# A change to a kernel

A Trainium2 kernel in raw Bass. Each change is traced through the code before it is run; then its result is given, and at the end why.

## The inputs

From the reference program:

~~~python
kernel_name = 'mk_prb_d1_jaxref_r4_f2f730'
~~~

The reference program's inputs, by name, type and shape:

~~~text
L0_attn_x: float32 [16, 512, 256]
L0_attn_Wq: float32 [256, 256]
L0_attn_Wk: float32 [256, 256]
L0_attn_Wv: float32 [256, 256]
L0_attn_Wo: float32 [256, 256]
L0_ffn_router_w: float32 [32, 256]
L0_ffn_router_bias: float32 [32]
L0_ffn_gate_w: float32 [32, 128, 256]
L0_ffn_up_w: float32 [32, 128, 256]
L0_ffn_down_w: float32 [32, 256, 128]
L0_ffn_sgate_w: float32 [512, 256]
L0_ffn_sup_w: float32 [512, 256]
L0_ffn_sdown_w: float32 [256, 512]
~~~

## The kernel

This version passes the check below. Parts that the changes do not touch are left out, as marked.

~~~python
from contextlib import ExitStack
import numpy as np
import concourse.bass as bass
from concourse import mybir
F32 = mybir.dt.float32
BF16 = mybir.dt.bfloat16
I32 = mybir.dt.int32
U32 = mybir.dt.uint32
ALU = mybir.AluOpType
ACT = mybir.ActivationFunctionType
AX = mybir.AxisListType
P = 128
BATCH, SEQ, D = 16, 512, 256
NT = SEQ // P
KC = D // P
NH, DH = 16, 16
NG, GH = 4, 4
E, TOPK, HE, HS = 32, 4, 128, 512
NM = HS // P
TOKENS = BATCH * SEQ
NPART = 3
Q_PART = [0, 0, 0, 1, 1, 2]
K_PART = [0, 1, 2, 0, 1, 0]
NSTACK = len(Q_PART)
KROWS = NSTACK * DH
MROWS = KROWS + NPART
# ... lines 27 to 35 left out
MAX_UNITS = [(0, 0, 4, 4), (1, 0, 4, 2), (2, 0, 2, 1), (2, 2, 2, 1), (3, 0, 2, 1), (3, 2, 2, 1)]
NU1 = len(MAX_UNITS)
NU2 = GH + 1
# ... lines 39 to 108 stand in the diff
    table = nc.dram_tensor("table", (TABLE, 2), I32, kind="Internal").ap()
    y_dram = nc.dram_tensor("y_dram", (TOKENS * TOPK, D), F32, kind="Internal").ap()
    ctx = ExitStack()
    with ctx:
        def sb(name, shape, dt=F32, where=None):
            return (where or ctx).enter_context(nc.sbuf_tensor(name, shape, dt))
        def sem(name):
            return ctx.enter_context(nc.semaphore(name))
# ... lines 117 to 119 left out
        counts = sb("counts", [P, E])
        ps_g = [ctx.enter_context(nc.psum_tensor(f"ps_g{i}", [P, 512], F32)) for i in range(3)]
        ps_u = [ctx.enter_context(nc.psum_tensor(f"ps_u{i}", [P, 2, 512], F32)) for i in range(2)]
# ... lines 123 to 127 left out
def phase_a(nc, sb_, sem, ident, identb, iota_e, counts, ps_g, ps_u, ps_av, x, wqkvr, wo, wgu_s, wd_s, bias,
            rope_cos, rope_sin, values, sum_dram, table):
    stack = ExitStack()
    with stack:
# ... lines 132 to 136 left out
        w_d = sb("w_d", [P, NM, D])
# ... lines 138 to 142 left out
        before = sb("before", [P, P], BF16)
# ... lines 144 to 151 left out
        xn = sb("xn", [P, NT, D])
        xn_t = sb("xn_t", [P, KC, SEQ])
# ... lines 154 to 158 left out
        q_t = sb("q_t", [P, NPART, KC, SEQ], BF16)
        k_t = sb("k_t", [P, NPART, KC, SEQ], BF16)
        v_new = sb("v_new", [P, NT, D])
        logits = sb("logits", [P, NT, E])
        q_st = sb("q_st", [P, NH, SEQ], BF16)
# ... lines 164 to 168 left out
        neg_t = sb("neg_t", [NPART * GH, 2, SEQ], BF16)
        probs = [sb(f"probs{i}", [P, NU2, 1024]) for i in range(2)]
        av = sb("av", [P, SEQ])
        rden = sb("rden", [P, NT, GH])
        attn = sb("attn", [P, NT, D])
        attn_t = sb("attn_t", [P, KC, SEQ])
        th = sb("th", [P, 2, SEQ])
        gth = sb("gth", [P, SEQ])
        hid = sb("hid", [P, NM, SEQ])
# ... lines 178 to 192 left out
        slotf = sb("slotf", [P, NT * TOPK])
        slot = sb("slot", [P, NT * TOPK], I32)
        dest_f = sb("dest_f", [P, NT * TOPK])
        entry = sb("entry", [P, NT * TOPK, 2], I32)
# ... lines 197 to 203 stand in the diff
        scattered = sem("scattered")
        xn_ready, parts_ready, v_placed = sem("xn_ready"), sem("parts_ready"), sem("v_placed")
        v_ready = sem("v_ready")
        passed_pool, passed_dve, passed_sp = sem("passed_pool"), sem("passed_dve"), sem("passed_sp")
        neg_parts, tanh_done, av_out, exps, chosen_ready = \
            sem("neg_parts"), sem("tanh_done"), sem("av_out"), sem("exps"), sem("chosen_ready")
        pe = {n: sem("pe_" + n) for n in ("xT", "qk", "vr", "qT", "kT", "gate", "up", "s1", "negT", "s2", "av", "avT",
                                          "aT", "sum", "rank")}
        dve_front, dve_chain, pool_chain, ex_ready, rope1 = \
            sem("dve_front"), sem("dve_chain"), sem("pool_chain"), sem("ex_ready"), sem("rope1")
        STACK_DMAS = NSTACK * 2
        SCATTERS = 2 * 16 * NT * TOPK
        def done(name, b, k):
            return b * TIMES[name] + k + 1
# ... lines 218 to 234 stand in the diff
            def link(self, b, ins, apart=False):
                ins.then_inc(self.s, 1)
                self.k = self.k % self.per + 1
                self.eng.wait_ge(self.s, b * self.per + self.k)
                if apart:
                    hold(self.eng, self.passed)
            def closed(self):
                assert self.k == self.per, (self.k, self.per)
        @block.sync
        def _(sp):
            sp.dma_start(w_qkvr[:, :, :], wqkvr.rearrange("(c p) n -> p c n", p=P)).then_inc(weights, 16)
            sp.dma_start(cos[:, :, :], rope_cos.rearrange("(t p) c -> p t c", p=P)).then_inc(weights, 16)
            sp.dma_start(sin[:, :, :], rope_sin.rearrange("(t p) c -> p t c", p=P)).then_inc(weights, 16)
            sp.dma_start(bias_bc[:, :], bias.partition_broadcast(P)).then_inc(weights, 16)
            sp.dma_start(w_gu[:, :, :], wgu_s.rearrange("(c p) n -> p c n", p=P)).then_inc(weights, 16)
            sp.dma_start(w_d[:, :, :], wd_s.rearrange("(c p) n -> p c n", p=P)).then_inc(weights, 16)
            sp.dma_start(w_o[:, :, :], wo.rearrange("(c p) n -> p c n", p=P)).then_inc(weights, 16)
            def tokens(dram, b):
                return dram[bass.ds(b * SEQ, SEQ), :].rearrange("(t p) d -> p t d", p=P)
            def stack_rows(nb, step, env):
                sp.wait_ge(S["q_t"], done("q_t", nb, NT - 1))
                sp.wait_ge(S["k_t"], done("k_t", nb, NT - 1))
                for c in range(KC):
                    if not env[3]:
                        sp.wait_ge(pe["s2"], nb * NG * NU2 - (KC - 1 - c) * 2 * NU2)
                    for dst, src, which in ((q_st, q_t, Q_PART), (k_st, k_t, K_PART)):
                        for s in range(NSTACK):
                            sp.dma_start(dst[DH * s:DH * (s + 1), 8 * c:8 * c + 8, :],
                                         src[:, which[s], c, :]
                                         ).then_inc(stacked[c], 16)
# ... lines 265 to 271 stand in the diff
                    if env[0].get((("xT", 0), 0)):
                        x_load(b + 1)
# ... lines 274 to 282 stand in the diff
                    sp.dma_start(tokens(sum_dram, b), osum[:, :, :]).then_inc(sum_out, 16)
            sp.dma_start(xin[:, :, :], tokens(x, 0)).then_inc(x_in, 16)
            sp.wait_ge(inited, 1)
# ... lines 286 to 292 stand in the diff
            blank = probs[0][:, :, :].rearrange("p u n -> p (u n)")[:, 0:2 * TABLE // P].bitcast(I32)
            chain = Chain(pool, pool_chain, 4 * NT, passed_pool)
            made = [0]
# ... lines 296 to 327 left out
            def qkv(nb, step, env):
                t = step[1]
                pool.wait_ge(S["rope"], done("rope", nb, t))
                chain.link(nb, pool.tensor_tensor(rqk[:], rp1[:, t % 2, :], rp2[:, t % 2, :], ALU.add))
                if not (env[3] and t < 2):
                    pool.wait_ge(pe["kT"], NT * nb + t - 1)
                hold(pool, passed_pool)
                chain.link(nb, pool.tensor_copy(parts[:, t % 2, 0, :], rqk[:]))
                pool.wait_ge(parts_ready, NT * nb + t)
                chain.link(nb, pool.tensor_tensor(rres[:], rqk[:], parts[:, t % 2, 0, :], ALU.subtract), apart=True)
                chain.link(nb, pool.tensor_copy(parts[:, t % 2, 1, :], rres[:]))
                pool.tensor_tensor(parts[:, t % 2, 2, :], rres[:], parts[:, t % 2, 1, :],
                                   ALU.subtract).then_inc(parts_ready, 1)
# ... lines 341 to 363 stand in the diff
            def xT(nb, step, env):
                t, bank = step[1], env[0][step, 0][0]
                act.wait_ge(pe["xT"], NT * nb + t + 1)
                if t == 0 and not env[3]:
                    act.wait_ge(pe["up"], NM * nb)
                nc.scalar.activation(xn_t[:, :, t * P:(t + 1) * P],
# ... lines 370 to 376 stand in the diff
                    if not env[3]:
                        act.wait_ge(chosen_ready, nb)
                nc.scalar.activation(v_new[:, t, :], ps_g[bank][:, 0:D], ACT.Copy).then_inc(v_ready, 1)
                nc.scalar.activation(logits[:, t, :], ps_g[bank][:, D:D + E], ACT.Copy).then_inc(S["logits"], 1)
            def partsT(nb, step, env):
                t = step[1]
                for k, (dst, p_, n) in enumerate(((q_t, "qT", "q_t"), (k_t, "kT", "k_t"))):
                    bank = env[0][step, k][0]
                    act.wait_ge(pe[p_], NT * nb + t + 1)
                    if t == 0 and k == 0:
                        for c in range(KC):
                            act.wait_ge(stacked[c], 16 * STACK_DMAS * nb)
                    nc.scalar.activation(
# ... lines 390 to 396 stand in the diff
                    act.wait_ge(S["hidden"], done("hidden", b, m - 2))
                else:
# ... lines 399 to 415 stand in the diff
                _, g, u = step
                act.wait_ge(pe["s2"], NG * NU2 * b + NU2 * g + u + 1)
                if u == 0:
                    act.wait_ge(pe["av"], NG * b + (g - 1 if g >= 2 else 0))
                nc.scalar.activation(probs[g % 2][:, u, :], ps_u[env[1][step][0]][:, :, :].rearrange("p a n -> p (a n)"),
                                     ACT.Exp, scale=SCALE).then_inc(S["probs"], 1)
            def out_av(b, step, env):
                g = step[1]
                act.wait_ge(pe["av"], NG * b + g + 1)
                act.wait_ge(pe["avT"], NG * b + g)
                nc.scalar.activation(av[:, :], ps_av[:, :], ACT.Copy).then_inc(av_out, 1)
            def aT(b, step, env):
                p_, bank = step[1], env[0][step, 0][0]
                act.wait_ge(pe["aT"], 2 * b + p_ + 1)
                act.wait_ge(pe["sum"], 2 * b)
# ... lines 431 to 447 stand in the diff
                    ins = nc.vector.bn_stats(stats[:, t, :], xin[:, t, :])
                front.link(nb, ins, apart=True)
                for t in range(NT):
# ... lines 451 to 468 stand in the diff
                                            ALU.mult).then_inc(xn_ready, 1)
            def qkv(nb, step, env):
                t, bank = step[1], env[0][step, 0][0]
                dve.wait_ge(pe["qk"], NT * nb + t + 1)
                if not (env[3] and t < 2):
                    dve.wait_ge(parts_ready, NT * nb + t - 1)
                def halves(a):
                    return a.rearrange("p (g s c) -> p g s c", g=2 * KC, s=2)
                nc.vector.tensor_tensor(rp1[:, t % 2, :].rearrange("p (g c) -> p g c", c=P),
                                        ps_g[bank][:, :].rearrange("p (g c) -> p g c", c=P),
                                        cos[:, t:t + 1, :].broadcast_to([P, 2 * KC, P]), ALU.mult).then_inc(rope1, 1)
                nc.vector.tensor_tensor(halves(rp2[:, t % 2, :]), halves(ps_g[bank][:, :])[:, :, ::-1, :],
                                        sin[:, t:t + 1, :].rearrange("p o (s c) -> p o s c", s=2
                                                                     ).broadcast_to([P, 2 * KC, 2, P // 2]), ALU.mult
# ... lines 483 to 497 stand in the diff
                i, h0, nh, per_bank = MAX_UNITS[u]
                ps = ps_u[env[1][step][0]]
                n = (i + 1) * P
                if u == 0:
                    dve.wait_ge(neg_parts, NG * b + max(0, g - 1))
                dve.wait_ge(pe["s1"], NG * NU1 * b + NU1 * g + u + 1)
# ... lines 504 to 507 left out
                nc.vector.tensor_reduce(neg[:, g % 2, i, h0:h0 + nh], src, AX.X, ALU.max, negate=True
                                        ).then_inc(S["row_max"], 1)
            def negsplit(b, step, env):
# ... lines 511 to 520 left out
            def avT(b, step, env):
                g, bank = step[1], env[0][step, 0][0]
                ps = ps_g[bank][:, :].rearrange("p (t h c) -> p t h c", t=NT, c=2 * DH)
                dve.wait_ge(pe["avT"], NG * b + g + 1)
                dve.wait_ge(pe["aT"], 2 * b)
                dve.wait_ge(S["attn"], NG * b + g)
                back.link(b, nc.vector.reciprocal(rden[:], ps[:, :, :, DH]))
                nc.vector.tensor_tensor(
                    attn[:, :, g * GH * DH:(g + 1) * GH * DH].rearrange("p t (h c) -> p t h c", c=DH),
# ... lines 530 to 536 stand in the diff
                    dve.wait_ge(sum_out, 16 * b)
                nc.vector.tensor_tensor(osum[:, 2 * p_:2 * p_ + 2, :],
                                        ps_u[u][:, p_, :].rearrange("p (t n) -> p t n", t=2),
                                        xres[:, 2 * p_:2 * p_ + 2, :], ALU.add).then_inc(S["sums"], 1)
            def route(b, step, env):
                dve.wait_ge(S["logits"], done("logits", b, NT - 1))
                dve.wait_ge(exps, b)
# ... lines 544 to 546 left out
                    ins = nc.vector.max(top_v[:, t, :], lg[:, t, :])
                back.link(b, ins, apart=True)
                for t in range(NT):
# ... lines 550 to 556 stand in the diff
                    top_f[:].rearrange("p t (j o) -> p (t j) o", o=1).broadcast_to([P, NT * TOPK, E]), ALU.is_equal))
                dve.wait_ge(pe["rank"], b)
                with nc.allow_low_precision(reason="zeros and ones are exact"):
                    nc.vector.tensor_reduce(chosen[:], onehot[:].rearrange("p t j e -> p t e j"), AX.X, ALU.add
                                            ).then_inc(chosen_ready, 1)
                top1 = top_v[:, :, 0:1]
# ... lines 563 to 572 stand in the diff
                def bc(a):
                    return a.rearrange("p (t o) -> p t o", o=1).broadcast_to([P, NT, TOPK])
                back.link(b, nc.vector.tensor_tensor(pr4[:], exo[:, :, E:E + TOPK], bc(zs[:, 1, :]), ALU.mult))
                back.link(b, nc.vector.tensor_reduce(zs[:, 2, :], pr4[:], AX.X, ALU.add))
                back.link(b, nc.vector.tensor_scalar(zs[:, 2, :], zs[:, 2, :], 1e-12, None, ALU.max))
# ... lines 578 to 588 stand in the diff
                back.link(b, ins)
                back.link(b, nc.vector.tensor_reduce(slotf[:], onehot[:].rearrange("p t j e -> p (t j) e"), AX.X,
# ... lines 591 to 602 stand in the diff
            def bank_of(step, k, env):
# ... lines 604 to 627 stand in the diff
                ps = bank_of(step, 0, env)
                pe_.wait_ge(xn_ready, NT * nb + t + 1)
# ... lines 630 to 644 stand in the diff
                for k, name in enumerate(("qT", "kT")):
                    ps = bank_of(step, k, env)[:, :].bitcast(BF16)
                    for a in range(NPART * KC):
                        lo = D * k + P * (a % KC)
# ... lines 649 to 663 stand in the diff
                ps = unit_of(step, env)
                if u == 0 and g % 2 == 0:
                    pe_.wait_ge(stacked[g // 2], 16 * STACK_DMAS * (b + 1))
# ... lines 667 to 676 left out
                ins.then_inc(pe["s1"], 1)
            def negT(b, step, env):
                g = step[1]
                ps = bank_of(step, 0, env)[:, :].bitcast(BF16)
                pe_.wait_ge(neg_parts, NG * b + g + 1)
                for t in range(NT):
                    ins = nc.tensor.transpose(ps[0:NPART * GH, t * P:(t + 1) * P],
                                              neg_p[:, g % 2, t, :, :].rearrange("p a h -> p (a h)"), identb[:])
                ins.then_inc(pe["negT"], 1)
            def s2(b, step, env):
# ... lines 687 to 693 stand in the diff
                else:
                    pieces = [(j // 2, (j % 2) * 2 * P, 2, GH * g + j) for j in range(GH)]
                    masks = [(0, 2 * P, 2), (1, 2 * P, 2)]
# ... lines 697 to 711 left out
            def av_(b, step, env):
# ... lines 713 to 718 left out
                for kt in range(NT):
                    n = SEQ - kt * P
                    for j in range(GH):
                        if kt == 2:
                            rhs = pr[:, GH, j * 2 * P:j * 2 * P + n]
                        else:
                            lo = {0: 0, 1: SEQ, 3: SEQ + 3 * P}[kt]
                            rhs = pr[:, j, lo:lo + n]
                        ins = nc.tensor.matmul(ps_av[2 * DH * j:2 * DH * (j + 1), kt * P:SEQ],
                                               v_pad[:, kt, GH * g + j, :], rhs, start=(kt == 0), stop=(kt == NT - 1),
                                               skip_group_check=True)
                ins.then_inc(pe["av"], 1)
            def avT(b, step, env):
                g = step[1]
                ps = bank_of(step, 0, env)
                pe_.wait_ge(av_out, NG * b + g + 1)
                for t in range(NT):
                    ins = nc.tensor.transpose(ps[:, t * P:(t + 1) * P], av[:, t * P:(t + 1) * P], ident[:])
                ins.then_inc(pe["avT"], 1)
            def aT(b, step, env):
                p_ = step[1]
                ps = bank_of(step, 0, env)
                pe_.wait_ge(S["attn"], done("attn", b, NG - 1))
                for t in range(2):
                    for c in range(KC):
                        lo = (t * KC + c) * P
# ... lines 745 to 760 stand in the diff
                        ins = nc.tensor.matmul(ps[:, p_, (t % 2) * D:(t % 2 + 1) * D], attn_t[:, c, t * P:(t + 1) * P],
                                               w_o[:, c, :], start=False, stop=(c == KC - 1), skip_group_check=True)
                ins.then_inc(pe["sum"], 1)
            def rank(b, step, env):
                ps = bank_of(step, 0, env)
                pe_.wait_ge(chosen_ready, b + 1)
                ch = chosen[:].rearrange("p t e -> p (t e)")
                nc.tensor.matmul(ps[:, 0:NT * E], before[:], ch, start=True, stop=False, skip_group_check=True)
                for k in range(1, NT):
                    nc.tensor.matmul(ps[:, k * E:NT * E], ones[:], ch[:, 0:(NT - k) * E], start=False, stop=False,
                                     skip_group_check=True)
                for k in range(NT):
                    ins = nc.tensor.matmul(ps[:, NT * E:(NT + 1) * E], ones[:], ch[:, k * E:(k + 1) * E], start=False,
                                           stop=(k == NT - 1), skip_group_check=True)
# ... lines 775 to 781 stand in the diff
    stack = ExitStack()
    with stack:
# ... lines 784 to 786 left out
        w_d = sb("we_d", [P, E, D])
# ... lines 788 to 814 left out
        ws, plan, plan_pe, ready = sem("ws"), sem("plan"), sem("plan_pe"), sem("ready")
# ... lines 816 to 838 left out
        def _(sp):
            sp.wait_ge(filled, 16 * E)
            sp.wait_ge(ready, 1)
            def stage(n, k, first):
                if k % 4:
                    return
                _, places = nc.values_load_multi_w_load_instructions(
# ... lines 846 to 1000 left out
            def link(ins):
                n_[0] += 1
                ins.then_inc(dchain, 1)
                dve.wait_ge(dchain, n_[0])
# ... lines 1005 to 1064 left out
    stack = ExitStack()
# ... lines 1066 to 1147 left out
~~~

## The check

Each version is built for the chip and then run in the instruction-level simulator with its race detector on. The run must end, and the outputs must be finite and agree with the reference within bounds. A version can fail by a data race, a semaphore race, a deadlock, NaN or inf, wrong values, a read of memory that it has not written, or a refusal by the build. The simulator fills memory that was never written with NaN and refuses most reads of bytes that still belong to an earlier tile.

## Change 1, to the kernel above

~~~diff
--- before.py
+++ after.py
@@ -39,70 +39,55 @@
 def hold(eng, passed):
     eng.sem_inc(passed, 1)
 def attention_steps(with_next):
-    s = [("ffn", 0), ("ffn", 1)]
-    s += [("s1", 0, 0), ("s1", 0, 1), ("route",), ("s1", 0, 2), ("ffn", 2), ("s1", 0, 3), ("s1", 0, 4), ("s1", 0, 5),
-          ("negsplit", 0)]
-    s += [("ffn", 3), ("negT", 0), ("s1", 1, 0), ("s1", 1, 1), ("rank",)]
-    if with_next:
-        s += [("ln",)]
-    nxt = {1: [], 2: [], 3: [], 4: []}
-    if with_next:
-        nxt = {1: [("xT", 0), ("xT", 1), ("xT", 2), ("xT", 3)],
-               2: [("qkv", 0), ("qkv", 1)], 3: [("partsT", 0), ("qkv", 2)],
-               4: [("partsT", 1), ("qkv", 3)]}
+    def nxt(*steps):
+        return list(steps) if with_next else []
+    s = [("route",), ("gate", 0), ("s1", 0, 0), ("up", 0), ("s1", 0, 1), ("gate", 1), ("exps",), ("s1", 0, 2), ("up", 1),
+         ("rank",), ("s1", 0, 3), ("rankA",), ("gate", 2), ("s1", 0, 4), ("up", 2), ("s1", 0, 5), ("negsplit", 0)]
+    fill = {
+        1: [[("up", 3), ("rankB",)], [("copy",)] + nxt(("lnA",)), nxt(("lnB",)) + [("rankC",)], [("scat", 0)] + nxt(("lnC",)),
+            nxt(("xT", 0), ("xT", 1), ("xT", 2), ("xT", 3)), nxt(("qk", 0)), nxt(("vr", 0))],
+        2: [[("av", 0)], nxt(("qk", 1)), [("avT", 0)] + nxt(("vr", 1)), [("scat", 1)], nxt(("qk", 2)), nxt(("vr", 2)),
+            nxt(("partsT", 0))],
+        3: [[("av", 1)], nxt(("qk", 3)), [("avT", 1)] + nxt(("vr", 3)), [], nxt(("partsT", 1)), [],
+            nxt(("partsT", 2))],
+    }
     for g in range(1, NG):
-        if g > 1:
-            s += [("s1", g, 0), ("negT", g - 1), ("s1", g, 1)]
-        fill = list(nxt[g])
+        f = fill[g]
+        if g == 1:
+            s += [("gate", 3)]
+        s += [("negT", g - 1), ("s1", g, 0)] + f[0] + [("s1", g, 1)] + f[1]
         for u in range(2, NU1):
-            s += [("s1", g, u)]
-            if u == 3 and fill:
-                s += [fill.pop(0)]
-            s += [("s2", g - 1, u - 2)]
-            if u == 2 and g > 1:
-                s += [("av", g - 2)]
-            if u == 4 and fill:
-                s += [fill.pop(0)]
-            if u == 4 and g > 1:
-                s += [("avT", g - 2)]
-        s += [("negsplit", g), ("s2", g - 1, 4)] + fill
-    s += nxt[4][:1]
-    s += [("negT", NG - 1), ("av", NG - 2)] + nxt[4][1:] + [("s2", NG - 1, 0), ("s2", NG - 1, 1), ("avT", NG - 2),
-          ("s2", NG - 1, 2), ("s2", NG - 1, 3), ("s2", NG - 1, 4)]
-    if with_next:
-        s += [("partsT", 2)]
-    s += [("av", NG - 1), ("down",)]
-    if with_next:
-        s += [("partsT", 3), ("stack",)]
-    s += [("avT", NG - 1), ("aT", 0), ("aT", 1), ("oproj", 0), ("oproj", 1)]
+            s += [("s1", g, u), ("s2", g - 1, u - 2)] + f[u]
+        s += [("negsplit", g), ("s2", g - 1, 4)] + f[6]
+    s += [("av", 2), ("negT", 3)] + nxt(("partsT", 3), ("stack",)) + [("scat", 2), ("scat", 3), ("down", 0), ("s2", 3, 0), ("avT", 2),
+          ("s2", 3, 1), ("s2", 3, 2), ("s2", 3, 3), ("s2", 3, 4), ("down", 1), ("av", 3), ("down", 2), ("avT", 3), ("down", 3),
+          ("aT", 0), ("aT", 1), ("oproj", 0), ("oproj", 1)]
     return s
-FIRST_STEPS = [("ln",)] + [("xT", t) for t in range(NT)] + [("qkv", 0), ("qkv", 1)] + \
-    [("partsT", 0), ("qkv", 2), ("partsT", 1), ("qkv", 3), ("partsT", 2), ("partsT", 3), ("stack",)]
-BANKS_OF = {"ffn": ("hidden", "hidden"), "negT": ("neg_t",), "avT": ("attn",), "xT": ("xn_t",), "qkv": ("rope", "logits"),
-            "partsT": ("q_t", "k_t"), "aT": ("attn_t",), "rank": ("slots",)}
-NEXT_STEPS = ("ln", "xT", "qkv", "partsT", "stack")
+FIRST_STEPS = [("lnA",), ("lnB",), ("lnC",)] + [("xT", t) for t in range(NT)] + \
+    [("qk", 0), ("vr", 0), ("qk", 1), ("vr", 1), ("partsT", 0), ("qk", 2), ("vr", 2), ("partsT", 1), ("qk", 3),
+     ("vr", 3), ("partsT", 2), ("partsT", 3), ("stack",)]
+BANKS_OF = {"gate": ("hidden",), "up": ("hidden",), "negT": ("neg_t",), "avT": ("attn",), "xT": ("xn_t",), "qk": ("rope",),
+            "vr": ("logits",), "partsT": ("q_t", "k_t"), "aT": ("attn_t",), "rank": ("ranked",)}
+NEXT_STEPS = ("lnA", "lnB", "lnC", "xT", "qk", "vr", "partsT", "stack")
 TIMES = {"hidden": NM, "neg_t": NG, "attn": NG, "xn_t": NT, "rope": NT, "logits": NT, "q_t": NT, "k_t": NT,
-         "attn_t": 2, "slots": 1, "row_max": NG * NU1, "probs": NG * NU2, "sums": 2}
-def bank_plan(steps, nbanks=3):
-    plan, last, seen, n = {}, [None] * nbanks, {}, 0
+         "attn_t": 2, "ranked": 1, "row_max": NG * NU1, "probs": NG * NU2, "sums": 2}
+def plans(steps, last_banks, last_units):
+    banks, units, last_banks, last_units = {}, {}, list(last_banks), list(last_units)
+    nb = nu = 0
     for step in steps:
+        idx, ahead = step[1] if len(step) > 1 else 0, int(step[0] in NEXT_STEPS)
         for k, name in enumerate(BANKS_OF.get(step[0], ())):
-            b = n % nbanks
-            n += 1
-            plan[step, k] = (b, last[b])
-            idx = step[1] if len(step) > 1 else 0
-            last[b] = (name, idx, step[0] in NEXT_STEPS)
-    return plan
-def unit_plan(steps):
-    plan, last, n = {}, [None, None], 0
-    for step in steps:
-        if step[0] in ("s1", "s2", "down"):
-            u = n % 2
-            n += 1
-            plan[step] = (u, last[u])
-            last[u] = {"s1": lambda: ("row_max", step[1] * NU1 + step[2]), "s2": lambda: ("probs", step[1] * NU2 + step[2]),
-                       "down": lambda: ("sums", 1)}[step[0]]()
-    return plan
+            banks[step, k] = (nb, last_banks[nb])
+            last_banks[nb] = (name, idx, ahead)
+            nb = (nb + 1) % len(last_banks)
+        if step[0] in ("s1", "s2") or step == ("down", 0):
+            units[step] = (nu, last_units[nu])
+            last_units[nu] = {"s1": ("row_max", idx * NU1 + step[-1], 0), "s2": ("probs", idx * NU2 + step[-1], 0),
+                              "down": ("sums", 1, 0)}[step[0]]
+            nu = (nu + 1) % len(last_units)
+    return banks, units, last_banks, last_units
+def one_later(last):
+    return [u and (u[0], u[1], u[2] - 1) for u in last]
 def block_kernel(nc, x, wqkvr, wo, wgu_s, wd_s, bias, wgu_e, wd_e, rope_cos, rope_sin, out):
     values = nc.dram_tensor("values", (E * REGION, D), F32, kind="Internal").ap()
     sum_dram = nc.dram_tensor("sum_dram", (TOKENS, D), F32, kind="Internal").ap()
@@ -197,7 +182,7 @@
         xs = sb("xs", [P, NT, D])
         S = {n: sem(n) for n in TIMES}
         consts, weights, inited, table_set = sem("consts"), sem("weights"), sem("inited"), sem("table_set")
-        copied = sem("copied")
+        xs_ready, slots = sem("xs_ready"), sem("slots")
         x_in, x_res, sum_out = sem("x_in"), sem("x_res"), sem("sum_out")
         stacked = [sem("stacked0"), sem("stacked1")]
         neg_rows = [sem("neg_rows0"), sem("neg_rows1")]
@@ -218,17 +203,19 @@
         block = stack.enter_context(nc.Block())
         body = attention_steps(True)
         tail = attention_steps(False)
-        def run(eng, handlers, per=None):
-            def steps(order, b, nb, first):
-                bp, up = bank_plan(order), unit_plan(order)
+        def run(eng, handlers):
+            def steps(order, b, nb, first, last_banks, last_units):
+                bp, up, lb, lu = plans(order, last_banks, last_units)
                 for step in order:
                     if step[0] in handlers:
                         handlers[step[0]](nb if step[0] in NEXT_STEPS else b, step, (bp, up, b, first))
-            steps(FIRST_STEPS, 0, 0, True)
-            steps(body, 0, 1, False)
+                return lb, lu
+            lb, lu = steps(FIRST_STEPS, 0, 0, True, [None] * 3, [None] * 2)
+            lb, lu = steps(body, 0, 1, False, one_later(lb), lu)
+            lb, lu = one_later(lb), one_later(lu)
             with eng.Fori(1, BATCH - 1) as b:
-                steps(body, b, b + 1, False)
-            steps(tail, BATCH - 1, None, False)
+                assert (lb, lu) == tuple(map(one_later, steps(body, b, b + 1, False, lb, lu)))
+            steps(tail, BATCH - 1, None, False, lb, lu)
         class Chain:
             def __init__(self, eng, s, per, passed):
                 self.eng, self.s, self.per, self.passed, self.k = eng, s, per, passed, 0
@@ -265,7 +252,7 @@
             def x_load(nb):
                 sp.wait_ge(xn_ready, NT * nb)
                 sp.dma_start(xin[:, :, :], tokens(x, nb)).then_inc(x_in, 16)
-            def ffn(b, step, env):
+            def gate(b, step, env):
                 if step[1] == 0:
                     sp.wait_ge(S["sums"], 2 * b)
                     sp.dma_start(xres[:, :, :], tokens(x, b)).then_inc(x_res, 16)
@@ -274,9 +261,8 @@
             def neg_store(b, step, env):
                 g = step[1]
                 sp.wait_ge(S["neg_t"], done("neg_t", b, g))
-                for p_ in range(NPART):
-                    sp.dma_start(q_st[KROWS + p_:KROWS + p_ + 1, GH * g:GH * g + GH, :],
-                                 neg_t[GH * p_:GH * p_ + GH, g % 2, :]).then_inc(neg_rows[g % 2], 16)
+                sp.dma_start(q_st[KROWS:MROWS, GH * g:GH * g + GH, :],
+                             neg_t[:, g % 2, :]).then_inc(neg_rows[g % 2], 16)
             def store(b, step, env):
                 if step[1] == 1:
                     sp.wait_ge(S["sums"], 2 * b + 2)
@@ -286,7 +272,7 @@
             sp.dma_start(table.rearrange("(p r) c -> p (r c)", p=P),
                          probs[0][:, :, :].rearrange("p u n -> p (u n)")[:, 0:2 * TABLE // P].bitcast(I32)
                          ).then_inc(table_set, 16)
-            run(sp, {"stack": stack_rows, "ffn": ffn, "negT": neg_store, "oproj": store})
+            run(sp, {"stack": stack_rows, "gate": gate, "negT": neg_store, "oproj": store})
             sp.wait_ge(sum_out, 16 * BATCH)
         @block.gpsimd
         def _(pool):
@@ -341,23 +327,24 @@
                 if t == NT - 1:
                     chain.closed()
             def place_v(b, step, env):
-                if step[1] == 1:
+                if step[1] == 0:
                     pool.wait_ge(v_ready, NT * (b + 1))
                     pool.wait_ge(pe["av"], NG * b)
                     hold(pool, passed_pool)
                     pool.tensor_copy(v_pad[:, :, :, 0:DH], v_new[:].rearrange("p t (h r) -> p t h r", r=DH)
                                      ).then_inc(v_placed, 1)
             def scatter(b, step, env):
-                pool.wait_ge(copied, b + 1)
-                pool.wait_ge(S["slots"], b + 1)
+                t = step[1]
+                pool.wait_ge(xs_ready, NT * b + NT)
+                pool.wait_ge(slots, b + 1)
                 hold(pool, passed_pool)
-                for k in range(NT * TOPK):
+                for k in range(TOPK * t, TOPK * (t + 1)):
                     pool.indirect_dma_start(table[:, :], bass.IndirectOffsetOnAxis(ap=slot[:, k:k + 1], axis=0),
                                             entry[:, k, :], None).then_inc(scattered, 16)
                     pool.indirect_dma_start(values[:, :], bass.IndirectOffsetOnAxis(ap=slot[:, k:k + 1], axis=0),
                                             xs[:, k // TOPK, :], None).then_inc(scattered, 16)
             pool.wait_ge(table_set, 16)
-            run(pool, {"qkv": qkv, "ffn": place_v, "rank": scatter})
+            run(pool, {"qk": qkv, "up": place_v, "scat": scatter})
             pool.wait_ge(scattered, SCATTERS * BATCH)
         @block.scalar
         def _(act):
@@ -370,7 +357,7 @@
                                      ps_g[bank][:, 0:D].rearrange("p (c n) -> p c n", c=KC), ACT.Copy
                                      ).then_inc(S["xn_t"], 1)
             def qkv(nb, step, env):
-                t, bank = step[1], env[0][step, 1][0]
+                t, bank = step[1], env[0][step, 0][0]
                 act.wait_ge(pe["vr"], NT * nb + t + 1)
                 if t == 0:
                     act.wait_ge(v_placed, nb)
@@ -390,7 +377,7 @@
                         dst[:, :, :, t * P:(t + 1) * P].rearrange("p a c n -> p (a c) n"),
                         ps_g[bank][:, :].bitcast(BF16)[:, 0:NPART * D].rearrange("p (a n) -> p a n", n=P), ACT.Copy
                     ).then_inc(S[n], 1)
-            def ffn(b, step, env):
+            def gate(b, step, env):
                 m = step[1]
                 act.wait_ge(pe["gate"], NM * b + m + 1)
                 if m >= 2:
@@ -399,17 +386,18 @@
                     act.wait_ge(S["hidden"], NM * b)
                 nc.scalar.activation(th[:, m % 2, :], ps_g[env[0][step, 0][0]][:, :], ACT.Tanh, scale=0.5
                                      ).then_inc(tanh_done, 1)
-                if m == 0:
-                    act.wait_ge(xn_ready, NT * (b + 1))
-                    act.wait_ge(scattered, SCATTERS * b)
-                    nc.scalar.activation(xs[:], xn[:], ACT.Copy).then_inc(copied, 1)
+            def copy(b, step, env):
+                act.wait_ge(xn_ready, NT * (b + 1))
+                act.wait_ge(scattered, SCATTERS * b)
+                for t in range(NT):
+                    nc.scalar.activation(xs[:, t, :], xn[:, t, :], ACT.Copy).then_inc(xs_ready, 1)
             def negT(b, step, env):
                 g, bank = step[1], env[0][step, 0][0]
                 act.wait_ge(pe["negT"], NG * b + g + 1)
                 if g >= 2:
-                    act.wait_ge(neg_rows[g % 2], 16 * NPART * (2 * b + g // 2))
+                    act.wait_ge(neg_rows[g % 2], 16 * (2 * b + g // 2))
                 else:
-                    act.wait_ge(neg_rows[g % 2], 16 * NPART * 2 * b)
+                    act.wait_ge(neg_rows[g % 2], 16 * 2 * b)
                 nc.scalar.activation(neg_t[:, g % 2, :], ps_g[bank][:, :].bitcast(BF16)[0:NPART * GH, 0:SEQ],
                                      ACT.Copy).then_inc(S["neg_t"], 1)
             def s2(b, step, env):
@@ -431,17 +419,17 @@
                 nc.scalar.activation(
                     attn_t[:, :, 2 * p_ * P:2 * (p_ + 1) * P].rearrange("p c (t n) -> p t c n", t=2),
                     ps_g[bank][:, :].rearrange("p (t c n) -> p t c n", t=2, c=KC), ACT.Copy).then_inc(S["attn_t"], 1)
-            def rank(b, step, env):
+            def exponentials(b, step, env):
                 act.wait_ge(ex_ready, b + 1)
                 nc.scalar.activation(exo[:, :, :], ex[:, :, :], ACT.Exp).then_inc(exps, 1)
             act.wait_ge(table_set, 16)
-            run(act, {"xT": xT, "qkv": qkv, "partsT": partsT, "ffn": ffn, "negT": negT, "s2": s2, "av": out_av, "aT": aT,
-                      "rank": rank})
+            run(act, {"xT": xT, "vr": qkv, "partsT": partsT, "gate": gate, "copy": copy, "negT": negT, "s2": s2,
+                      "av": out_av, "aT": aT, "exps": exponentials})
         @block.vector
         def _(dve):
-            front = Chain(dve, dve_front, 2 + 3 + 3 * 4, passed_dve)
-            back = Chain(dve, dve_chain, NM + 3 * NG + NG + 6 + 13, passed_dve)
-            def ln(nb, step, env):
+            front = Chain(dve, dve_front, 2 + 3 + 3 * 3, passed_dve)
+            back = Chain(dve, dve_chain, NM + 3 * NG + NG + 6 + 12, passed_dve)
+            def ln_a(nb, step, env):
                 dve.wait_ge(x_in, 16 * (nb + 1))
                 dve.wait_ge(xn_ready, NT * nb)
                 for t in range(NT):
@@ -451,18 +439,20 @@
                     ins = nc.vector.bn_aggr(mv[:, t, :], stats[:, t, :])
                 front.link(nb, ins)
                 front.link(nb, nc.vector.tensor_scalar(ve[:], mv[:, :, 1], EPS, None, ALU.add))
+            def ln_b(nb, step, env):
                 front.link(nb, nc.vector.tensor_scalar(rs_t[:].bitcast(I32), ve[:].bitcast(I32), 1, None,
                                                        ALU.arith_shift_right))
                 front.link(nb, nc.vector.tensor_scalar(rs[:].bitcast(I32), rs_t[:].bitcast(I32), -1.0, MAGIC,
                                                        ALU.mult, ALU.add))
-                for _ in range(4):
+                for _ in range(3):
                     front.link(nb, nc.vector.scalar_tensor_tensor(out=rs_t[:], in0=rs[:], scalar=-0.5, in1=rs[:],
                                                                   op0=ALU.mult, op1=ALU.mult))
                     front.link(nb, nc.vector.tensor_tensor(rs_t[:], rs_t[:], ve[:], ALU.mult))
                     front.link(nb, nc.vector.scalar_tensor_tensor(out=rs[:], in0=rs_t[:], scalar=1.5, in1=rs[:],
                                                                   op0=ALU.add, op1=ALU.mult))
                 front.closed()
-                dve.wait_ge(copied, nb)
+            def ln_c(nb, step, env):
+                dve.wait_ge(xs_ready, NT * nb)
                 dve.wait_ge(pe["xT"], NT * nb)
                 for t in range(NT):
                     nc.vector.tensor_scalar(xn[:, t, :], xin[:, t, :], mv[:, t, 0:1], rs[:, t:t + 1], ALU.subtract,
@@ -483,15 +473,16 @@
                                         ).then_inc(S["rope"], 1)
             def ffn(b, step, env):
                 m = step[1]
+                (g_bank, _), (u_bank, _) = env[0][("gate", m), 0], env[0][step, 0]
                 dve.wait_ge(tanh_done, NM * b + m + 1)
                 dve.wait_ge(S["hidden"], NM * b + m)
                 back.link(b, nc.vector.scalar_tensor_tensor(out=gth[:], in0=th[:, m % 2, :], scalar=1.0,
-                                                            in1=ps_g[env[0][step, 0][0]][:, :], op0=ALU.add,
+                                                            in1=ps_g[g_bank][:, :], op0=ALU.add,
                                                             op1=ALU.mult))
                 dve.wait_ge(pe["up"], NM * b + m + 1)
                 dve.wait_ge(pe["sum"], 2 * b)
                 nc.vector.scalar_tensor_tensor(out=hid[:, m, :], in0=gth[:], scalar=0.5,
-                                               in1=ps_g[env[0][step, 1][0]][:, :], op0=ALU.mult, op1=ALU.mult
+                                               in1=ps_g[u_bank][:, :], op0=ALU.mult, op1=ALU.mult
                                                ).then_inc(S["hidden"], 1)
             def s1(b, step, env):
                 _, g, u = step
@@ -530,7 +521,7 @@
                     ps[:, :, :, 0:DH], rden[:].rearrange("p t (h o) -> p t h o", o=1).broadcast_to([P, NT, GH, DH]),
                     ALU.mult).then_inc(S["attn"], 1)
             def oproj(b, step, env):
-                p_, u = step[1], env[1][("down",)][0]
+                p_, u = step[1], env[1][("down", 0)][0]
                 dve.wait_ge(pe["sum"], 2 * b + p_ + 1)
                 if p_ == 0:
                     dve.wait_ge(x_res, 16 * (b + 1))
@@ -550,7 +541,6 @@
                     ins = nc.vector.max_index(top_i[:, t, :], top_v[:, t, :], lg[:, t, :])
                 back.link(b, ins)
                 back.link(b, nc.vector.tensor_copy(top_f[:], top_i[:, :, 0:TOPK]))
-                dve.wait_ge(scattered, SCATTERS * b)
                 back.link(b, nc.vector.tensor_tensor(
                     onehot[:].rearrange("p t j e -> p (t j) e"),
                     iota_e[:].rearrange("p (o e) -> p o e", o=1).broadcast_to([P, NT * TOPK, E]),
@@ -563,10 +553,10 @@
                 nc.vector.tensor_tensor(ex[:, :, 0:E], lg[:], top1.broadcast_to([P, NT, E]), ALU.subtract)
                 nc.vector.tensor_tensor(ex[:, :, E:E + TOPK], top_v[:, :, 0:TOPK],
                                         top1.broadcast_to([P, NT, TOPK]), ALU.subtract).then_inc(ex_ready, 1)
+                dve.wait_ge(S["ranked"], b)
                 back.link(b, nc.vector.tensor_tensor(base[:], counts[:], region[:], ALU.add))
-            def rank(b, step, env):
-                bank = env[0][step, 0][0]
-                dve.wait_ge(S["slots"], b)
+            def rank_a(b, step, env):
+                dve.wait_ge(scattered, SCATTERS * b)
                 dve.wait_ge(exps, b + 1)
                 back.link(b, nc.vector.tensor_reduce(zs[:, 0, :], exo[:, :, 0:E], AX.X, ALU.add))
                 back.link(b, nc.vector.reciprocal(zs[:, 1, :], zs[:, 0, :]))
@@ -578,11 +568,16 @@
                 back.link(b, nc.vector.reciprocal(zs[:, 3, :], zs[:, 2, :]))
                 back.link(b, nc.vector.tensor_tensor(
                     entry[:, :, 1].bitcast(F32).rearrange("p (t j) -> p t j", t=NT), pr4[:], bc(zs[:, 3, :]), ALU.mult))
+            def rank_b(b, step, env):
+                bank = env[0][("rank",), 0][0]
+                dve.wait_ge(slots, b)
                 dve.wait_ge(pe["rank"], b + 1)
                 ps = ps_g[bank][:, 0:NT * E].rearrange("p (t e) -> p t e", t=NT)
                 back.link(b, nc.vector.tensor_tensor(
                     pos[:], ps, base[:].rearrange("p (o e) -> p o e", o=1).broadcast_to([P, NT, E]), ALU.add))
-                back.link(b, nc.vector.tensor_tensor(counts[:], counts[:], ps_g[bank][:, NT * E:(NT + 1) * E], ALU.add))
+                nc.vector.tensor_tensor(counts[:], counts[:], ps_g[bank][:, NT * E:(NT + 1) * E], ALU.add
+                                        ).then_inc(S["ranked"], 1)
+            def rank_c(b, step, env):
                 for t in range(NT):
                     ins = nc.vector.tensor_tensor(onehot[:, t, :, :], onehot[:, t, :, :],
                                                   pos[:, t:t + 1, :].broadcast_to([P, TOPK, E]), ALU.mult)
@@ -591,12 +586,12 @@
                                                      ALU.add))
                 back.link(b, nc.vector.tensor_copy(entry[:, :, 0], dest_f[:]))
                 back.link(b, nc.vector.tensor_scalar(dest_f[:], dest_f[:], float(SEQ * TOPK), None, ALU.add))
-                nc.vector.tensor_copy(slot[:], slotf[:]).then_inc(S["slots"], 1)
+                nc.vector.tensor_copy(slot[:], slotf[:]).then_inc(slots, 1)
             dve.wait_ge(consts, N_CONSTS)
             dve.wait_ge(weights, 16 * 7)
             nc.vector.tensor_scalar(region[:], iota_e[:], float(REGION), None, ALU.mult)
-            run(dve, {"ln": ln, "qkv": qkv, "ffn": ffn, "s1": s1, "negsplit": negsplit, "avT": avT, "oproj": oproj,
-                      "route": route, "rank": rank})
+            run(dve, {"lnA": ln_a, "lnB": ln_b, "lnC": ln_c, "qk": qkv, "up": ffn, "s1": s1, "negsplit": negsplit,
+                      "avT": avT, "oproj": oproj, "route": route, "rankA": rank_a, "rankB": rank_b, "rankC": rank_c})
             back.closed()
         @block.tensor
         def _(pe_):
@@ -604,24 +599,15 @@
                 bp, up, b, first = env
                 bank, prev = bp[step, k]
                 if prev is not None:
-                    name, idx, nxt = prev
-                    pe_.wait_ge(S[name], done(name, b + 1 if nxt and not first else b, idx))
-                elif not first:
-                    for name, n in TIMES.items():
-                        if name in ("xn_t", "rope", "logits", "q_t", "k_t"):
-                            pe_.wait_ge(S[name], n * (b + 1))
-                        elif name in ("hidden", "neg_t", "attn", "attn_t", "slots"):
-                            pe_.wait_ge(S[name], n * b)
+                    name, idx, ahead = prev
+                    pe_.wait_ge(S[name], done(name, b + ahead, idx))
                 return ps_g[bank]
             def unit_of(step, env):
                 bp, up, b, first = env
                 unit, prev = up[step]
                 if prev is not None:
-                    name, idx = prev
-                    pe_.wait_ge(S[name], done(name, b, idx))
-                else:
-                    for name in ("row_max", "probs", "sums"):
-                        pe_.wait_ge(S[name], TIMES[name] * b)
+                    name, idx, ahead = prev
+                    pe_.wait_ge(S[name], done(name, b + ahead, idx))
                 return ps_u[unit]
             def xT(nb, step, env):
                 t = step[1]
@@ -630,15 +616,16 @@
                 for c in range(KC):
                     ins = nc.tensor.transpose(ps[:, c * P:(c + 1) * P], xn[:, t, c * P:(c + 1) * P], ident[:])
                 ins.then_inc(pe["xT"], 1)
-            def qkv(nb, step, env):
-                t = step[1]
-                pe_.wait_ge(S["xn_t"], done("xn_t", nb, t))
-                for k, (name, lo, n) in enumerate((("qk", 0, 2 * D), ("vr", 2 * D, D + E))):
-                    ps = bank_of(step, k, env)
+            def project(name, lo, n):
+                def handler(nb, step, env):
+                    t = step[1]
+                    pe_.wait_ge(S["xn_t"], done("xn_t", nb, t))
+                    ps = bank_of(step, 0, env)
                     for c in range(KC):
                         ins = nc.tensor.matmul(ps[:, 0:n], xn_t[:, c, t * P:(t + 1) * P], w_qkvr[:, c, lo:lo + n],
                                                start=(c == 0), stop=(c == KC - 1))
                     ins.then_inc(pe[name], 1)
+                return handler
             def partsT(nb, step, env):
                 t = step[1]
                 pe_.wait_ge(parts_ready, NT * nb + t + 1)
@@ -649,15 +636,16 @@
                         ins = nc.tensor.transpose(ps[:, a * P:(a + 1) * P], parts[:, t % 2, a // KC, lo:lo + P],
                                                   identb[:])
                     ins.then_inc(pe[name], 1)
-            def ffn(b, step, env):
-                m = step[1]
-                for k, name in enumerate(("gate", "up")):
-                    ps = bank_of(step, k, env)
+            def hidden_part(name, k):
+                def handler(b, step, env):
+                    m = step[1]
+                    ps = bank_of(step, 0, env)
                     for c in range(KC):
                         lo = HS * k + P * m
                         ins = nc.tensor.matmul(ps[:, :], w_gu[:, c, lo:lo + P], xn_t[:, c, :], start=(c == 0),
                                                stop=(c == KC - 1))
                     ins.then_inc(pe[name], 1)
+                return handler
             def s1(b, step, env):
                 _, g, u = step
                 i, h0, nh, per_bank = MAX_UNITS[u]
@@ -687,7 +675,7 @@
                 _, g, u = step
                 ps = unit_of(step, env)
                 if u == 0:
-                    pe_.wait_ge(neg_rows[g % 2], 16 * NPART * (2 * b + g // 2 + 1))
+                    pe_.wait_ge(neg_rows[g % 2], 16 * (2 * b + g // 2 + 1))
                 if u < GH:
                     pieces = [(0, 0, 0, GH * g + u), (1, 0, 1, GH * g + u), (1, 3 * P, 3, GH * g + u)]
                     masks = [(0, SEQ, 1), (1, 3 * P, 2)]
@@ -745,16 +733,17 @@
                         ins = nc.tensor.transpose(ps[:, lo:lo + P], attn[:, 2 * p_ + t, c * P:(c + 1) * P], ident[:])
                 ins.then_inc(pe["aT"], 1)
             def down(b, step, env):
-                ps = unit_of(step, env)
-                pe_.wait_ge(S["hidden"], done("hidden", b, NM - 1))
-                for t in range(NT):
-                    for m in range(NM):
-                        nc.tensor.matmul(ps[:, t // 2, (t % 2) * D:(t % 2 + 1) * D], hid[:, m, t * P:(t + 1) * P],
-                                         w_d[:, m, :], start=(t % 2 == 0 and m == 0), stop=False,
-                                         skip_group_check=True)
+                t = step[1]
+                if t == 0:
+                    unit_of(step, env)
+                    pe_.wait_ge(S["hidden"], done("hidden", b, NM - 1))
+                ps = ps_u[env[1][("down", 0)][0]]
+                for m in range(NM):
+                    nc.tensor.matmul(ps[:, t // 2, (t % 2) * D:(t % 2 + 1) * D], hid[:, m, t * P:(t + 1) * P],
+                                     w_d[:, m, :], start=(t % 2 == 0 and m == 0), stop=False, skip_group_check=True)
             def oproj(b, step, env):
                 p_ = step[1]
-                ps = ps_u[env[1][("down",)][0]]
+                ps = ps_u[env[1][("down", 0)][0]]
                 pe_.wait_ge(S["attn_t"], done("attn_t", b, p_))
                 for t in (2 * p_, 2 * p_ + 1):
                     for c in range(KC):
@@ -775,7 +764,8 @@
                 ins.then_inc(pe["rank"], 1)
             pe_.wait_ge(consts, N_CONSTS)
             pe_.wait_ge(weights, 16 * 7)
-            run(pe_, {"xT": xT, "qkv": qkv, "partsT": partsT, "ffn": ffn, "s1": s1, "negT": negT, "s2": s2, "av": av_,
+            run(pe_, {"xT": xT, "qk": project("qk", 0, 2 * D), "vr": project("vr", 2 * D, D + E), "partsT": partsT,
+                      "gate": hidden_part("gate", 0), "up": hidden_part("up", 1), "s1": s1, "negT": negT, "s2": s2, "av": av_,
                       "avT": avT, "aT": aT, "down": down, "oproj": oproj, "rank": rank})
 def phase_bcd(nc, sb_, sem, ident, iota_e, counts, ps_g, ps_u, ps_av, wgu_e, wd_e, values, sum_dram, table, y_dram,
               out):
~~~

### Trace

1. The hunks in order.
   - Step lists and plans: `ffn` becomes `gate`/`up`, `qkv` becomes `qk`/`vr`, `ln` becomes three parts, the routing becomes `rankA/B/C`, `exps`, `copy` and four `scat`, and `down` becomes four steps. `plans` replaces `bank_plan` and `unit_plan`. `TIMES` gains `ranked` and loses `slots`.
   - Semaphores: `copied` becomes `xs_ready` (four per block), and `slots` becomes a plain semaphore.
   - `run`: last users of the banks `ps_g` and units `ps_u` are carried across blocks.
   - SP: one `neg_store` DMA into `q_st[KROWS:MROWS, ...]` with `neg_rows` += 16; `gate` loads `xres`.
   - Pool: `place_v` at `up` 0; scatters split by `t`.
   - ACT: `vr` takes plan index 0; `copy` writes `xs` per tile; `exps` is its own step.
   - DVE: three Newton rounds, chain lengths changed, `counts` increments `S["ranked"]`, waits on `scattered` and `slots` moved.
   - PE: `bank_of`/`unit_of` use the carried owner; `project`, `hidden_part` and `down` are split.

2. Chain lengths. Front: `bn_stats`, `bn_aggr`, add, shift and magic make 5 links, plus 3*3 makes 14, and `2 + 3 + 3 * 3` is 14. The starting estimate is off by about 3.4%, and each round roughly squares the error (0.17%, 5e-6, then below fp32 rounding), so three rounds suffice. Back: only the `counts` link goes away, so 13 becomes 12. Both counts agree.

3. Is the merged `neg_store` DMA legal? The destination is [3, 4, 512] and the source [12, 512], both 6144 elements. `neg_p` is transposed as `"p a h -> p (a h)"`, so source row 4a+h goes to destination (a, h), which is the flat order. Differing shapes are already accepted in `stack_rows`: [16, 8, 512] from [128, 512]. The destination partition step is in dim 0 only, as the Trainium skill's DMA page requires. PE's wait in `s2` became `16 * (2 * b + g // 2 + 1)`: for g = 2, b = 0 that is 32, met by the stores of g = 0 and g = 2. This closes.

4. Can `xn` be overwritten under the `xs` copy? ACT's `copy` of block b increments `xs_ready` to 4(b+1), and `ln_c` for nb = b+1 has `dve.wait_ge(xs_ready, NT * nb)`, the same number. `copy` itself has `act.wait_ge(scattered, SCATTERS * b)`, so the old `xs` has been read. Closed by those two waits.

5. Is `entry` protected now that the `scattered` wait left `route`? The first write of `entry` in a block is at the end of `rank_a`, which begins with `dve.wait_ge(scattered, SCATTERS * b)`. `entry[:, :, 0]` and `slot` come later on the same engine. `onehot` in `route` is not read by any scatter. Closed.

6. `counts` is no longer linked. Its next reader is `base` in the following `route`, after `dve.wait_ge(S["ranked"], b)`; the previous block's add raises `ranked` to b. Closed for that read.

7. Banks in `FIRST_STEPS`: xT 0..3 take 0, 1, 2, 0; qk0 takes 1, vr0 2, qk1 0, vr1 1; partsT0 takes 2 and 0; qk2 takes 1, vr2 2; partsT1 takes 0 and 1. Each wait names an earlier step: partsT0's second bank waits for `rope` 1, and qk2 waits for `logits` 1. DVE `qk` 2 wants `parts_ready` 1, which Pool's `qk` 0 supplies. No cycle is seen here.

8. Banks in the body, with `nb` starting at 0. Banked steps in list order:
   - gate0: bank 0
   - up0: bank 1
   - gate1: bank 2
   - up1: bank 0, waiting for hidden 0
   - rank: bank 1, waiting for hidden 0 (up0's release)
   - gate2: bank 2, waiting for hidden 1
   - up2: bank 0, waiting for hidden 1
   - gate3: bank 1, previous owner `rank`

   `exps`, `rankA`, `s1`, `route` and `negsplit` are not in `BANKS_OF`, so they take no bank. Up to up2 the releases come from `up` 0 and `up` 1 on DVE, whose inputs PE has already issued.

9. What does gate3 wait for? `BANKS_OF` has `"rank": ("ranked",)`, so the owner is `("ranked", 0, 0)`. `bank_of` runs `pe_.wait_ge(S[name], done(name, b + ahead, idx))`. With `TIMES["ranked"]` = 1 and b = 0 this is `ranked` >= 1. The only increment of `S["ranked"]` is the `counts` add in `rank_b`. Where does `rankB` stand on DVE?

10. The list for g = 1 is `s += [("gate", 3)]`, then `[("negT", g - 1), ("s1", g, 0)] + f[0]`, with `f[0] = [("up", 3), ("rankB",)]`. The order is therefore gate3, negT 0, s1(1,0), up3, rankB.
    - PE has handlers for gate3, negT, s1 and up3, and issues them in that order.
    - DVE has none for gate3 or negT. After `negsplit` 0 it takes s1(1,0), then up3, then rankB.

11. DVE at s1(1,0), b = 0, has `dve.wait_ge(pe["s1"], NG * NU1 * b + NU1 * g + u + 1)`, which is 7. PE has raised `pe["s1"]` to 6 with s1(0,0..5). The seventh increment is PE's s1(1,0), which stands behind gate3. PE stands at gate3 with `ranked` >= 1, and `ranked` is still 0 because DVE has not reached rankB.

12. Could something else break the cycle? A wait on PE's own stream holds its later instructions, and the same goes for DVE. Even if DVE passed s1(1,0), `ffn` of up3 waits `tanh_done` >= 4, which needs gate3's matmul, and it too stands before rankB. So two separate edges close the cycle: PE gate3 needs DVE rankB, and DVE rankB stands behind both s1(1,0) and up3. The initial owners do not matter, because `rank` takes bank 1 inside the same body.

13. Does anything earlier in block 0 fail? Before gate3 the run has only `FIRST_STEPS`, `route`, three gate/up pairs, `rank`, `rankA` and the first group's s1. ACT's tanh precedes DVE's read of the same bank through `tanh_done`. `exps` follows `ex_ready`, and `rank_a` follows `exps`. `place_v` at `up` 0 waits `v_ready` 4, given by the first vr steps. None of the printed lines races here.

14. Remaining places, briefly. The `assert (lb, lu) == ...` compares lists in which every bank is overwritten within the body, so it holds. `down` finds its unit through the key `("down", 0)` and zeroes bits only at `t % 2 == 0 and m == 0`, as before.

15. Weighing. The only fault found is the cycle at gate3 in block 0: PE waits for `ranked`, and DVE waits for `pe["s1"]` >= 7. It does not depend on timing, and it is met before any scatter or copy of block 0. The forecast is that the kernel stops there with both engines waiting for ever.

Verdict before the run: it deadlocks (chance of passing: 3 in 100).

### Result

The version deadlocked.

~~~text
DeadlockException: Deadlock detected!
simulate(): machine quiescent with 11 timeline(s) still parked — deadlock:
  Core 0: ACT waits for PE, PE waits for ACT.
  The program has branches, so an instruction said to be still to come may never run.
  Core 0: ACT is stuck at I-855 (Activation, kernel.py:356): pe_xT (Sem139) is 3 and must be >= 4. PE I-2367 (Matmult, kernel.py:617) would add 1, but comes 2 instructions after I-2365, where PE is stuck; 8 more instructions would add to it.
  Core 0: PE is stuck at I-2365 (EventSemaphore, just before kernel.py:617): xn_t (Sem103) is 3 and must be >= 5. ACT I-855 (Activation, kernel.py:356) would add 1, but ACT is stuck at it; 8 more instructions would add to it.
  Core 0: SP is stuck at I-63 (EventSemaphore, just before kernel.py:249): q_t (Sem106) is 0 and must be >= 4. ACT I-866 (Activation, kernel.py:376) would add 1, but comes 7 instructions after I-855, where ACT is stuck; 11 more instructions would add to it.
  Core 0: PL is stuck at I-284 (TensorTensor, kernel.py:317): rope (Sem104) is 0 and must be >= 1. DVE
~~~

## Trying a fix

PE waits for `xn_t` >= 5 with `xn_t` at 3; ACT's fourth activation waits for `pe_xT` >= 4. In `FIRST_STEPS`, `("xT", 3)` reuses bank 0, last owned by `("xn_t", 0, 1)`. The new `bank_of` computes `done("xn_t", 0 + 1, 0)` = 5, having dropped the old `not first` case; 1 is right. The prologue needs b = -1, which also fits `one_later`. The message's last PL line is cut. Two later cycles need reordering. Steps 9 to 12 give `gate` 3 waiting for `ranked`, so `rankB` must precede it. `("down", 0)` holds one of two units until `oproj`, but `("s2", 3, 1)` takes that unit and waits for `sums` >= 2b + 2, behind itself; `down` 0 belongs after `("s2", 3, 4)`. List order cures both while keeping the plans.

~~~diff
--- before.py
+++ after.py
@@ -45,5 +45,5 @@
          ("rank",), ("s1", 0, 3), ("rankA",), ("gate", 2), ("s1", 0, 4), ("up", 2), ("s1", 0, 5), ("negsplit", 0)]
     fill = {
-        1: [[("up", 3), ("rankB",)], [("copy",)] + nxt(("lnA",)), nxt(("lnB",)) + [("rankC",)], [("scat", 0)] + nxt(("lnC",)),
+        1: [[("up", 3)], [("copy",)] + nxt(("lnA",)), nxt(("lnB",)) + [("rankC",)], [("scat", 0)] + nxt(("lnC",)),
             nxt(("xT", 0), ("xT", 1), ("xT", 2), ("xT", 3)), nxt(("qk", 0)), nxt(("vr", 0))],
         2: [[("av", 0)], nxt(("qk", 1)), [("avT", 0)] + nxt(("vr", 1)), [("scat", 1)], nxt(("qk", 2)), nxt(("vr", 2)),
@@ -55,11 +55,11 @@
         f = fill[g]
         if g == 1:
-            s += [("gate", 3)]
+            s += [("rankB",), ("gate", 3)]
         s += [("negT", g - 1), ("s1", g, 0)] + f[0] + [("s1", g, 1)] + f[1]
         for u in range(2, NU1):
             s += [("s1", g, u), ("s2", g - 1, u - 2)] + f[u]
         s += [("negsplit", g), ("s2", g - 1, 4)] + f[6]
-    s += [("av", 2), ("negT", 3)] + nxt(("partsT", 3), ("stack",)) + [("scat", 2), ("scat", 3), ("down", 0), ("s2", 3, 0), ("avT", 2),
-          ("s2", 3, 1), ("s2", 3, 2), ("s2", 3, 3), ("s2", 3, 4), ("down", 1), ("av", 3), ("down", 2), ("avT", 3), ("down", 3),
+    s += [("av", 2), ("negT", 3)] + nxt(("partsT", 3), ("stack",)) + [("scat", 2), ("scat", 3), ("s2", 3, 0), ("avT", 2),
+          ("s2", 3, 1), ("s2", 3, 2), ("s2", 3, 3), ("s2", 3, 4), ("down", 0), ("down", 1), ("av", 3), ("down", 2), ("avT", 3), ("down", 3),
           ("aT", 0), ("aT", 1), ("oproj", 0), ("oproj", 1)]
     return s
@@ -211,5 +211,5 @@
                         handlers[step[0]](nb if step[0] in NEXT_STEPS else b, step, (bp, up, b, first))
                 return lb, lu
-            lb, lu = steps(FIRST_STEPS, 0, 0, True, [None] * 3, [None] * 2)
+            lb, lu = steps(FIRST_STEPS, -1, 0, True, [None] * 3, [None] * 2)
             lb, lu = steps(body, 0, 1, False, one_later(lb), lu)
             lb, lu = one_later(lb), one_later(lu)
~~~

With b = -1 the prologue waits for counts of block 0, and body 0 sees the same owners through `one_later`. `rankB` needs only `rank`, which PE issues earlier, so `ranked` rises before `gate` 3. No unit is taken between `down` 0 and `oproj`. Chain counts stay the same. The remaining risk is a race or a wrong value in lines left out or first reached now, such as the merged `neg_store`; a pass is more likely than not. Chance of passing: 77 in 100.

The patched version passed the check.

The pass confirms that the patched lists and prologue run to the end; it was not run on a chip, and no run tested any hunk alone. The patch cures the fault and keeps the carried owners. It gives up `rankB` after `up` 3 and `down` 0 as work ahead of the last `s2` steps. In "`rankB` needs only `rank`", "only" is false: `rank_b` also waits for `slots` >= b, raised earlier by DVE's own `rank_c`.

## Why change 1 failed

An owner's wait must count the block of the steps that raise it, and that raise must not stand behind the wait. Before the change `b + 1 if nxt and not first else b` gave the prologue its own block, `rank` stood after `("ffn", 3)`, and `("down",)` stood after `("s2", NG - 1, 4)`. By the code, a chip would hang too: the increment sits behind the wait.

The trace in hindsight. The outcome was reached by a wrong cause: steps 9 to 12 found a real cycle at `gate` 3, but the run stops earlier. Step 7 is false in "Each wait names an earlier step" and "No cycle is seen here": it checked owners without counting `done`. Step 15 is false in "the kernel stops there" and, in naming `pe["s1"]`, in the pair: the message has PE and ACT. Step 13 asks whether anything earlier fails but looks for races, so it passes `FIRST_STEPS`, where the run stops. Step 14 is right on the key and the bits of `down` but does not look at its place: its unit is now taken before the five last `s2`. Step 8 is false in giving all releases up to `up` 2 to `up` 0 and `up` 1: the banks of `gate` 0, `up` 0 and `gate` 1 were last owned by `partsT` steps of the prologue. The "only" list of step 13 also leaves out `exps` and `negsplit` 0. The patched version has neither later cycle; no run showed either of them alone.

To carry over. When a plan carries the last owner of a bank or unit across blocks, compute the awaited semaphore value for the prologue as well as the body, and check that no owner's release depends, directly or through another engine, on an instruction that stands behind the next taker's wait.
